# A change to a kernel

A Trainium2 kernel in raw Bass. Each change is traced through the code before it is run; then its result is given, and at the end why.

## The inputs

The reference program's inputs, by name, type and shape:

~~~text
x: float32 [2708, 512]
adj: int32 [2708, 2708]
L0_gnn_w_self: float32 [512, 512]
L0_gnn_w_neigh: float32 [512, 512]
L1_gnn_W_self: float32 [512, 512]
L1_gnn_b_self: float32 [512]
L1_gnn_W_nb: float32 [512, 512]
L1_gnn_b_nb: float32 [512]
L1_gnn_W_comb: float32 [1024, 512]
L1_gnn_b_comb: float32 [512]
L2_gnn_W_nb: float32 [512, 512]
L2_gnn_b_nb: float32 [512]
L2_gnn_W_line: float32 [512, 512]
L2_gnn_b_line: float32 [512]
L3_gnn_W: float32 [8, 512, 64]
L3_gnn_a1: float32 [8, 64]
L3_gnn_a2: float32 [8, 64]
~~~

## The kernel

This version passes the check below. Parts that the changes do not touch are left out, as marked.

~~~python
import concourse.bass as bass
from concourse import mybir
from contextlib import ExitStack
DT = mybir.dt
ALU = mybir.AluOpType
ACT = mybir.ActivationFunctionType
AX = mybir.AxisListType
RMAX = bass.bass_isa.ReduceOp.max
P = 128
N = 2708
D = 512
NT = (N + P - 1) // P
NP = NT * P
TAIL = N - (NT - 1) * P
KT = D // P
H, O = 8, 64
OC = O + 1
MC = 96
PB = D // MC
NB = (NT + PB - 1) // PB
KEEP = 64
EPS = 1e-5
H_SCALE = 2.0 ** 11
W_SCALE = 2.0 ** 8
Y_SCALE = 2.0 ** 8
UNSCALE = 1.0 / (H_SCALE * W_SCALE)
EDGE = 2.0
def pipeline(eng, stages, period=2, begin=None, until=None):
    high, low = max(l for l, _ in stages), min(l for l, _ in stages)
    first, last = period - low, NT - 2 - high
    turns = max(0, (last - first + 1) // period)
    def step(u, base):
        for lead, fn in stages:
            if isinstance(u, int):
                if 0 <= u + lead < NT:
                    fn(u + lead, (u + lead) % period)
            else:
                fn(u + lead, (base + lead) % period)
    for u in range(-high if begin is None else begin, first if until is None else until):
        step(u, u)
    if until is not None:
        return
    if turns > 0:
        with eng.Fori(first, first + (turns - 1) * period + 1, period) as u:
            for k in range(period):
                step(u + k, first + k)
    for u in range(first + turns * period, NT - low):
        step(u, u)
def inner(t, least):
    return not isinstance(t, int) or t >= least
def gnn_program(nc, x_in, adj, w_self0, w_neigh0, w_self1, b_self1, w_nb1, b_nb1, w_comb, b_comb,
                w_nb2, b_nb2, w_line2, b_line2, w3, a1, a2, out):
    ctx = ExitStack()
    with ctx:
        f32, f16, bf16, u8, i32 = DT.float32, DT.float16, DT.bfloat16, DT.uint8, DT.int32
        def sb(name, shape, dt):
            return ctx.enter_context(nc.sbuf_tensor(name, shape, dt))
        sems = {}
        def S(name):
            if name not in sems:
                sems[name] = ctx.enter_context(nc.semaphore(name))
            return sems[name]
        w_parts = nc.dram_tensor("w_parts", [5, P, 2 * KT * D], f16).ap()
        self_rows = nc.dram_tensor("self_rows", [NT, P, D], f32).ap()
        h0_row = nc.dram_tensor("h0_row", [NT, P], f32).ap()
        ratio_rows = nc.dram_tensor("ratio_rows", [H * NT, P], f32).ap()
        ratio_flat = ratio_rows.rearrange("a b -> (a b)")
        V = sb("neigh_code", [P, NT, NP], u8)
        X = sb("residual", [P, NT, D], f32)
        Yr = sb("products", [P, NT * H * OC + MC - OC], f32)
        Z = sb("arena", [P, 14080], f32)
        SMALL = sb("small", [P, 416], f32)
        def carve(region, byte, shape, dt):
            size = {f32: 4, i32: 4, f16: 2, bf16: 2, u8: 1}[dt]
            count = 1
            for n in shape:
                count *= n
            v = region[:, byte // 4: byte // 4 + (count * size + 3) // 4].bitcast(dt)
            if len(shape) == 1:
                return v
            names = "abcd"[:len(shape)]
            return v.rearrange(f"p ({' '.join(names)}) -> p {' '.join(names)}", **dict(zip(names[1:], shape[1:])))
# ... lines 83 to 85 left out
        Y = Yr[:, 0:NT * D].bitcast(f16).rearrange("p (t s n) -> p t s n", s=2, n=D)
# ... lines 87 to 127 left out
        wh_sum = tmpb
        raw = carve(Xf, 0, [5, KT, D], f32)
        a12 = carve(Xf, 40960, [2, D], f32)
        wc = carve(Vf, 0, [2, KT, D], f32)
# ... lines 132 to 145 left out
        has = carve(SMALL, 440, [NT], f32)
# ... lines 147 to 154 left out
        before = carve(SMALL, 1048, [NT + P], bf16)
        tri = carve(SMALL, 1348, [P], bf16)
        PS = ctx.enter_context(nc.psum_tensor("PS", [P, 8, D], f32))
# ... lines 158 to 164 left out
        def everyone(eng, k):
            eng.drain().then_inc(S("phase"), 1)
            eng.wait_ge(S("phase"), 4 * k)
        SPLITS = [(0, 0, 0), (1, 1, 1), (2, 3, 2), (3, 4, 0), (4, 5, 0)]
        MATRIX = [m for _, m, _ in SPLITS]
        MATS = {1: [1, 3], 2: [4, 5], 3: [2]}
        def parts_of(m):
            return Wt[:, 0] if m == 0 else parts[m % 2]
        def rows(k):
            return P if k < NT - 1 else TAIL
        def parity_count(t, s):
            return 8 * (t - s) + 16
        def adj_count(t, s4):
            return 4 * (t - s4) + 16
        def unit(h2, hh, jt):
            return (2 * h2 + hh) * NT + jt
        def head_col(region, h2, hh, jt):
            return region[:, :, :].rearrange("p h t -> p (h t)")[:, bass.ds(unit(h2, hh, jt), 1)]
        def wh_tile(h2, hh, jt):
            return Yr[:, bass.ds(unit(h2, hh, jt) * OC, MC)]
        def heads(eng, work, before=None, extra={}):
            def head(h2, hh):
                n = 2 * h2 + hh
# ... lines 188 to 200 left out
            head(0, 1)
            with eng.Fori(1, H // 2, 1) as h2:
                head(h2, 0)
                head(h2, 1)
            for jt in sorted(extra):
                extra[jt](H - 1)
        def project_dve(dve, l, part="all"):
            b0 = NT * l
            if l >= 2:
                dve.wait_ge(S("g_x"), NT * (l - 2) + 4 if part == "first tiles" else NT * (l - 1))
            def rows_of(t, s):
                return x_stage[:, s, :] if l == 0 else X[:, t, :]
            def add_sums(t, s4):
                dve.wait_ge(S(f"xr{s4}"), adj_count(t, s4))
                dve.scalar_tensor_tensor(tmpa[:, :], biasA[:, :], s_col[:, bass.ds(t, 1)], own0[:, t, :],
                                         ALU.mult, ALU.add).then_inc(S("p_t0"), 1)
            def add_relu(t, s4):
                dve.wait_ge(S("p_t0"), t + 1)
                dve.scalar_tensor_tensor(X[:, t, :], tmpa[:, :], 0.0, X[:, t, :], ALU.max, ALU.add)\
                    .then_inc(S("p_x1"), 1)
            def statistics(t, s4):
                if l == 0:
                    dve.wait_ge(S(f"x{s4}"), adj_count(t, s4))
                if l == 1:
                    dve.wait_ge(S("p_x1"), t + 1)
                dve.memset(spare[:, 0:1], 0.0)
                dve.bn_stats(st6[:, s4 % 2, :], rows_of(t, s4)).then_inc(S("p_st"), 1)
            def variance(t, s4):
                s = s4 % 2
                dve.wait_ge(S("p_st"), b0 + t + 1)
                dve.memset(spare[:, 1:2], 0.0)
                dve.bn_aggr(mv[:, s, :], st6[:, s, :]).then_inc(S("p_mv"), 1)
            def add_eps(t, s4):
                s = s4 % 2
                dve.wait_ge(S("p_mv"), b0 + t + 1)
                dve.tensor_scalar_add(veps[:, s, :], mv[:, s, 1:2], EPS).then_inc(S("p_var"), 1)
            def invert(t, s4):
                s = s4 % 2
                dve.wait_ge(S("p_sd"), b0 + t + 1)
                dve.reciprocal(rs[:, s, :], sd[:, s, :]).then_inc(S("p_rs"), 1)
            def normalise_rows(t, s4):
                s = s4 % 2
                dve.wait_ge(S("p_rs"), b0 + t + 1)
                dve.tensor_scalar(xn[:, s, :], rows_of(t, s4), mv[:, s, 0:1], rs[:, s, :], ALU.subtract, ALU.mult)\
                    .then_inc(S("p_xn"), 1)
                if l == 0:
                    dve.wait_ge(S("p_xn"), t + 1)
                    dve.tensor_scalar(h0col[:, bass.ds(t, 1)], xn[:, s, 0:1], 0.0, 1.0 / H_SCALE, ALU.max, ALU.mult)\
                        .then_inc(S("p_h0"), 1)
            def low_part(t, s4):
                s = s4 % 2
                dve.wait_ge(S("p_hi"), b0 + t + 1)
                if inner(t, 2):
                    dve.wait_ge(S("p_tr"), b0 + t - 1)
                dve.scalar_tensor_tensor(h_lo[:, s, :], xn[:, s, :], 0.0, h_hi[:, s, :], ALU.max, ALU.subtract)\
                    .then_inc(S("p_lo"), 1)
            def results(t, s4):
                s = s4 % 2
                if l in (1, 2) and isinstance(t, int) and t == NT - 1:
                    aggregate_dve(dve, l, "first tiles")
                if l < 3:
                    dve.wait_ge(S("p_mm"), b0 + t + 1)
                if l == 1:
                    if inner(t, 2):
                        dve.wait_ge(S(f"own_out{s}"), parity_count(t, s) - 16)
                    dve.scalar_tensor_tensor(stage[:, s, :], PS[:, 2 + s, :], UNSCALE, biasB[:, :],
                                             ALU.mult, ALU.add).then_inc(S("p_own"), 1)
                if l == 2:
                    if inner(t, 1):
                        dve.wait_ge(S("p_q3"), t)
                    dve.scalar_tensor_tensor(tmpa[:, :], PS[:, 2 + s, :], UNSCALE, biasA[:, :],
                                             ALU.mult, ALU.add).then_inc(S("p_q1"), 1)
                    dve.wait_ge(S("p_q1"), t + 1)
                    dve.scalar_tensor_tensor(tmpb[:, :], tmpa[:, :], 0.01, tmpa[:, :], ALU.mult, ALU.max)\
                        .then_inc(S("p_q2"), 1)
                    dve.wait_ge(S("p_q2"), t + 1)
                    dve.tensor_tensor(X[:, t, :], X[:, t, :], tmpb[:, :], ALU.add).then_inc(S("p_q3"), 1)
                if l == 3:
                    dve.wait_ge(S("p_f"), 2 * t + 2)
                    r = rows(t) if isinstance(t, int) else P
                    if inner(t, 1):
                        dve.wait_ge(S("wh_sum"), t)
                    total = wh_sum.rearrange("p (h o) -> p h o", o=O)
                    dve.tensor_tensor(total[0:r], Wh[0:r, :, t, 0:O], total[0:r], ALU.add).then_inc(S("wh_sum"), 1)
                    return
                dve.wait_ge(S("p_yhi"), b0 - NT + t + 1)
                dve.scalar_tensor_tensor(Y[:, t, 1, :], PS[:, 4 + s, :], Y_SCALE * UNSCALE, Y[:, t, 0, :],
                                         ALU.mult, ALU.subtract).then_inc(S("p_free"), 1)
            if l == 1:
                stages = [(4, add_sums), (3, invert), (4, add_relu), (3, normalise_rows), (4, statistics),
                          (2, low_part), (4, variance), (4, add_eps)]
            else:
                stages = [(4, statistics), (3, invert), (4, variance), (3, normalise_rows), (4, add_eps), (2, low_part)]
            if l > 0:
                stages.append((-2 if l == 3 else -1, results))
            if part == "first tiles":
                pipeline(dve, stages, until=0)
            else:
                pipeline(dve, stages, period=4 if l < 2 else 2, begin=0 if part == "rest" else None)
        def project_act(act, l):
            b0 = NT * l
            def deviation(t, s):
                act.wait_ge(S("p_var"), b0 + t + 1)
                act.activation(sd[:, s, :], veps[:, s, :], ACT.Sqrt, scale=1.0 / H_SCALE ** 2).then_inc(S("p_sd"), 1)
            def high_part(t, s):
                act.wait_ge(S("p_xn"), b0 + t + 1)
                if inner(t, 2):
                    act.wait_ge(S("p_tr"), b0 + t - 1)
                act.activation(h_hi[:, s, :], xn[:, s, :], ACT.Relu).then_inc(S("p_hi"), 1)
            def transposed(t, s):
                act.wait_ge(S("p_tr"), b0 + t + 1)
                if inner(t, 2):
                    act.wait_ge(S("p_mm"), b0 + t - 1)
                act.activation(hT[:, s].rearrange("p a b -> p (a b)"), PS[:, s, :].bitcast(f16), ACT.Copy)\
                    .then_inc(S("p_hT"), 1)
            def results(t, s):
                act.wait_ge(S("p_mm"), b0 + t + 1)
                if l == 0:
                    act.activation(own0[:, t, :], PS[:, 2 + s, :], ACT.Copy, scale=UNSCALE).then_inc(S("p_free"), 1)
                elif l < 3:
                    act.activation(Y[:, t, 0, :], PS[:, 4 + s, :], ACT.Copy, scale=Y_SCALE * UNSCALE)\
                        .then_inc(S("p_yhi"), 1)
                else:
                    act.activation(Wh[:, :, t, 0:O], PS[:, 2 + s, :].rearrange("p (h o) -> p h o", o=O), ACT.Copy,
                                   scale=UNSCALE).then_inc(S("p_f"), 1)
                    act.activation(f1[:, :, bass.ds(t, 1)], PS[:, 4 + s, 0:H].unsqueeze(2), ACT.Copy,
                                   scale=UNSCALE).then_inc(S("p_f"), 1)
                    act.activation(f2[:, :, bass.ds(t, 1)], PS[:, 4 + s, H:2 * H].unsqueeze(2), ACT.Copy,
                                   scale=UNSCALE).then_inc(S("p_free"), 1)
            pipeline(act, [(-1, results), (1, transposed), (4, deviation), (3, high_part)])
        def project_pe(pe, l):
            b0 = NT * l
            if l == 0:
                pe.wait_ge(S("w_lo"), 1)
            else:
                pe.wait_ge(S("wt"), 16 * sum(len(MATS[k]) for k in range(1, l + 1)))
            if l == 3:
                pe.wait_ge(S("fw_lo"), 1)
            def turn(t, s):
                pe.wait_ge(S("p_lo"), b0 + t + 1)
                if inner(t, 2):
                    pe.wait_ge(S("p_hT"), b0 + t - 1)
                for part, h in enumerate((h_hi, h_lo)):
                    for k in range(KT):
                        c = part * KT + k
                        ins = pe.transpose(PS[:, s, :].bitcast(f16)[:, c * P:(c + 1) * P],
                                           h[:, s, k * P:(k + 1) * P], ident_h[:, :])
                ins.then_inc(S("p_tr"), 1)
            def products(t, s):
                pe.wait_ge(S("p_hT"), b0 + t + 1)
                if inner(t, 2):
                    pe.wait_ge(S("p_free"), b0 + t - 1)
                outs = [(PS[:, 2 + s, :], lambda part, k: Wt[:, 0, part, k, :])]
                if l in (1, 2):
                    outs.append((PS[:, 4 + s, :], lambda part, k: Wt[:, 1, part, k, :]))
                if l == 3:
                    outs.append((PS[:, 4 + s, 0:2 * H], lambda part, k: Fw[:, part, k, :]))
                for hpart, wparts in ((0, (0, 1)), (1, (0,))):
                    for k in range(KT):
                        for dst, w in outs:
                            for wpart in wparts:
                                ins = pe.matmul(dst, hT[:, s, hpart * KT + k, :], w(wpart, k),
                                                start=hpart == 0 and k == 0 and wpart == 0,
                                                stop=hpart == 1 and k == KT - 1)
                ins.then_inc(S("p_mm"), 1)
            pipeline(pe, [(1, turn), (0, products)])
        def aggregate_dve(dve, l, part="rest"):
            b0 = NT * (l - 1)
            def neighbours(t, s):
                if inner(t, 2):
                    dve.wait_ge(S("g_mm"), b0 + t - 1)
                dve.tensor_scalar(blk[:, s], V[:, :, bass.ts(t, P)], 2.0, None,
                                  ALU.is_ge if l == 1 else ALU.is_equal).then_inc(S("g_blk"), 1)
                if l == 2:
                    dve.tensor_scalar(V[:, :, bass.ts(t, P)], V[:, :, bass.ts(t, P)], 2.0, None, ALU.is_ge)\
                        .then_inc(S("g_v"), 1)
            def update(t, s):
                if isinstance(t, int) and t == NT - 2:
                    project_dve(dve, l + 1, "first tiles")
                dve.wait_ge(S("g_mm"), b0 + t + 1)
                if inner(t, 1):
                    dve.wait_ge(S("g_x"), b0 + t)
                if l == 1:
                    dve.wait_ge(S(f"own_in{s}"), parity_count(t, s))
                    dve.scalar_tensor_tensor(tmpa[:, :], PS[:, 6 + s, :], rdeg[:, bass.ds(t, 1)], stage[:, s, :],
                                             ALU.mult, ALU.add).then_inc(S("g_t1"), 1)
                    dve.wait_ge(S("g_t1"), b0 + t + 1)
                    dve.scalar_tensor_tensor(X[:, t, :], tmpa[:, :], 0.0, X[:, t, :], ALU.max, ALU.add)\
                        .then_inc(S("g_x"), 1)
                else:
                    dve.scalar_tensor_tensor(tmpa[:, :], PS[:, 6 + s, :], rcnt[:, bass.ds(t, 1)], biasC[:, :],
                                             ALU.mult, ALU.add).then_inc(S("g_t1"), 1)
                    dve.wait_ge(S("g_t1"), b0 + t + 1)
                    dve.scalar_tensor_tensor(tmpb[:, :], tmpa[:, :], 0.01, tmpa[:, :], ALU.mult, ALU.max)\
                        .then_inc(S("g_t2"), 1)
                    dve.wait_ge(S("g_t2"), t + 1)
                    dve.scalar_tensor_tensor(X[:, t, :], tmpb[:, :], has[:, bass.ds(t, 1)], X[:, t, :],
                                             ALU.mult, ALU.add).then_inc(S("g_x"), 1)
            if part == "first tiles":
                pipeline(dve, [(1, neighbours), (-1, update)], until=0)
                return
            if l == 2:
                dve.wait_ge(S("p_q3"), NT)
            pipeline(dve, [(1, neighbours), (-1, update)], begin=0)
        def aggregate_pe(pe, l):
            b0 = NT * (l - 1)
            pe.wait_ge(S("p_free"), NT * (l + 1))
            def aggregate(t, s):
                pe.wait_ge(S("g_blk"), b0 + t + 1)
                if inner(t, 2):
                    pe.wait_ge(S("g_t1"), b0 + t - 1)
                for j in range(NT):
                    for part in range(2):
                        ins = pe.matmul(PS[:, 6 + s, :], blk[:, s, j, :], Y[:, j, part, :],
                                        start=j == 0 and part == 0, stop=j == NT - 1 and part == 1)
                ins.then_inc(S("g_mm"), 1)
            pipeline(pe, [(0, aggregate)])
        by_rows = "(t p) k -> p t k"
        @block.sync
        def _(sp):
            sp.dma_start(raw[:, 0], w_self0.rearrange(by_rows, p=P)).then_inc(S("raw0"), 16)
            def load_x(t, s4):
                if inner(t, 4):
                    sp.wait_ge(S("p_xn"), t - 3)
                if isinstance(t, int) and t == NT - 1:
                    sp.dma_start(x_stage[0:TAIL, s4, :], x_in[t * P:N, :]).then_inc(S(f"x{s4}"), 16)
                else:
                    sp.dma_start(x_stage[:, s4, :], x_in[bass.ts(t, P), :]).then_inc(S(f"x{s4}"), 16)
            pipeline(sp, [(0, load_x)], period=4)
            sp.dma_start(raw[:, 1], w_self1.rearrange(by_rows, p=P)).then_inc(S("raw1"), 16)
            sp.dma_start(wc[:, 0], w_comb[0:D, :].rearrange(by_rows, p=P)).then_inc(S("wc0"), 16)
            with nc.allow_non_contiguous_dma(reason="biases as columns"):
                sp.dma_start(bcol[:, 0, :], b_self1.rearrange("(t p) -> p t", p=P)).then_inc(S("bcol"), 16)
                sp.dma_start(bcol[:, 1, :], b_nb1.rearrange("(t p) -> p t", p=P)).then_inc(S("bcol"), 16)
            sp.dma_start(raw[:, 2], w_nb1.rearrange(by_rows, p=P)).then_inc(S("raw2"), 16)
            sp.dma_start(wc[:, 1], w_comb[D:2 * D, :].rearrange(by_rows, p=P)).then_inc(S("wc1"), 16)
            sp.dma_start(biasB[:, :], b_comb.partition_broadcast(P)).then_inc(S("biasB"), 16)
            sp.dma_start(raw[:, 3], w_line2.rearrange(by_rows, p=P)).then_inc(S("raw3"), 16)
            sp.dma_start(raw[:, 4], w_nb2.rearrange(by_rows, p=P)).then_inc(S("raw4"), 16)
            sp.dma_start(a12[:, 0, :], a1.rearrange("h o -> (h o)").partition_broadcast(P)).then_inc(S("a12"), 16)
            sp.dma_start(a12[:, 1, :], a2.rearrange("h o -> (h o)").partition_broadcast(P)).then_inc(S("a12"), 16)
            sp.wait_ge(S("w_tr"), KT)
            sp.dma_start(raw[:, 0], w_neigh0.rearrange(by_rows, p=P)).then_inc(S("raw0"), 16)
            sp.wait_ge(S("h0_sb"), 1)
            sp.dma_start(h0_row[:, :], h0T[0:NT, :]).then_inc(S("h0_dram"), 16)
            sp.wait_ge(S("h0_dram"), 16)
            sp.dma_start(h0_all[:, :], h0_row.rearrange("a b -> (a b)").partition_broadcast(P)).then_inc(S("h0_all"), 16)
            sp.wait_ge(S("w_tr"), 2 * KT)
            for k in range(KT):
                sp.dma_start(raw[:, 1, k, :].rearrange("p (h o) -> p h o", o=O),
                             w3[:, k * P:(k + 1) * P, :].rearrange("h p o -> p h o")).then_inc(S("raw1"), 16)
            for m in (1, 2, 3):
                sp.wait_ge(S("w_lo"), m + 1)
                sp.dma_start(w_parts[m - 1], parts_of(m).rearrange("p a b c -> p (a b c)"))\
                  .then_inc(S(f"w_out{m % 2}"), 16)
            sp.wait_ge(S("fw32"), 1)
            sp.wait_ge(S("rcols"), 1)
            sp.wait_ge(S("w_tr"), 5 * KT)
            def load_adj(t, s):
                if inner(t, 4):
                    sp.wait_ge(S("b_mask"), t - 3)
                    sp.wait_ge(S("b_rowsum"), t - 3)
                    sp.wait_ge(S("b_s"), t - 3)
                if isinstance(t, int) and t == NT - 1:
                    sp.dma_start(adj_in[0:TAIL, s, :], adj[t * P:N, :]).then_inc(S(f"adj{s}"), 16)
                else:
                    sp.dma_start(adj_in[:, s, :], adj[bass.ts(t, P), :]).then_inc(S(f"adj{s}"), 16)
            pipeline(sp, [(0, load_adj)], period=4)
            sp.wait_ge(S("w_out0"), 32)
            sp.wait_ge(S("w_out1"), 48)
            def load_weights(layer):
                for n, m in enumerate(MATS[layer]):
                    sp.dma_start(Wt[:, n].rearrange("p a b c -> p (a b c)"), w_parts[m - 1]).then_inc(S("wt"), 16)
            sp.wait_ge(S("b_mask"), NT)
            sp.wait_ge(S("x_clear"), 1)
            def load_x1(t, s):
                if inner(t, 4):
                    sp.wait_ge(S("p_x1"), t - 3)
                if isinstance(t, int) and t == NT - 1:
                    sp.dma_start(X[0:TAIL, t, :], x_in[t * P:N, :]).then_inc(S(f"xr{s}"), 16)
                else:
                    sp.dma_start(X[:, t, :], x_in[bass.ts(t, P), :]).then_inc(S(f"xr{s}"), 16)
            def store_own(t, s4):
                s = s4 % 2
                sp.wait_ge(S("p_own"), t + 1)
                sp.dma_start(self_rows[t], stage[:, s, :]).then_inc(S(f"own_out{s}"), 16)
            pipeline(sp, [(6, load_x1), (-1, store_own)], period=4, until=-2)
            sp.wait_ge(S("phase"), 8)
            load_weights(1)
            pipeline(sp, [(6, load_x1), (-1, store_own)], period=4, begin=-2)
            for s in range(2):
                sp.wait_ge(S(f"own_out{s}"), 16 * (NT // 2))
            def load_own(t, s):
                if inner(t, 2):
                    sp.wait_ge(S("g_t1"), t - 1)
                sp.dma_start(stage[:, s, :], self_rows[t]).then_inc(S(f"own_in{s}"), 16)
            sp.wait_ge(S("p_mm"), 2 * NT)
            load_weights(2)
            sp.dma_start(biasA[:, :], b_line2.partition_broadcast(P)).then_inc(S("bias2"), 16)
            sp.dma_start(biasC[:, :], b_nb2.partition_broadcast(P)).then_inc(S("bias2"), 16)
            pipeline(sp, [(0, load_own)])
            sp.wait_ge(S("p_mm"), 3 * NT)
            load_weights(3)
            sp.wait_ge(S("r_sb"), 2)
            sp.dma_start(ratio_rows[0:P, :], rT[:, 0, :]).then_inc(S("r_dram"), 16)
            sp.dma_start(ratio_rows[P:H * NT, :], rT[0:H * NT - P, 1, :]).then_inc(S("r_dram"), 16)
            sp.wait_ge(S("r_dram"), 32)
            def load_ratio(h, first, last):
                sp.dma_start(ratio[h % 2][:, first:last], ratio_flat[h * NP + first:h * NP + last].partition_broadcast(P))\
                  .then_inc(S(f"ratio{h % 2}"), 16)
            load_ratio(0, 0, NP)
            sp.wait_ge(S("x_iso"), 1)
            load_ratio(1, 0, NP - D)
            sp.wait_ge(S("x_iso"), NT)
            load_ratio(1, NP - D, NP)
            for h in range(2, H):
                sp.wait_ge(S("l_relu"), NT * (h - 1))
                load_ratio(h, 0, NP)
            for first, last in ((0, H - 2), (H - 2, H)):
                cols = slice(first * O, last * O)
                sp.wait_ge(S("l_x"), last)
                sp.dma_start(out[0:(NT - 1) * P, cols].rearrange("(t p) c -> p t c", p=P), X[:, 0:NT - 1, cols])\
                  .then_inc(S("out"), 16)
                sp.dma_start(out[(NT - 1) * P:N, cols], X[0:TAIL, NT - 1, cols]).then_inc(S("out"), 16)
            sp.wait_ge(S("out"), 64)
        @block.gpsimd
        def _(pool):
            for m in (ident_f, ident_h, ident_b):
                pool.memset(m[:, :], 0.0).then_inc(S("zeroed"), 1)
            pool.wait_ge(S("zeroed"), 3)
            for m in (ident_f, ident_h, ident_b):
                pool.affine_select(out=m[:, :], in_=m[:, :], compare_op=ALU.not_equal, fill=1.0,
                                   base=0, pattern=[[-1, P]], channel_multiplier=1).then_inc(S("ident"), 1)
            pool.wait_ge(S("p_mm"), NT)
            pool.memset(mask[:, :, N:NP], 0.0).then_inc(S("cst0"), 1)
            pool.memset(before[:, 0:NT], 0.0).then_inc(S("cst0"), 1)
            pool.memset(before[:, NT:NT + P], 1.0 / EDGE).then_inc(S("cst0"), 1)
            pool.memset(tri[:, 0:P], 1.0 / EDGE).then_inc(S("cst0"), 1)
            pool.memset(pick[:, :, :], 0.0).then_inc(S("cst0"), 1)
            pool.wait_ge(S("cst0"), 5)
            pool.affine_select(out=tri[:, 0:P], in_=tri[:, 0:P], compare_op=ALU.is_ge, fill=0.0,
                               base=0, pattern=[[1, P]], channel_multiplier=-1).then_inc(S("cst"), 1)
            pool.affine_select(out=pick[:, :, :], in_=pick[:, :, :], compare_op=ALU.not_equal, fill=1.0,
                               base=0, pattern=[[-1, NT], [0, P]], channel_multiplier=1).then_inc(S("cst"), 1)
            everyone(pool, 1)
            everyone(pool, 2)
            pool.wait_ge(S("fmax"), 2)
            pool.partition_all_reduce(gmax[:, :, :].rearrange("p a b -> p (a b)"),
                                      fmax[:, :, :].rearrange("p a b -> p (a b)"), P, RMAX).then_inc(S("gmax"), 1)
            everyone(pool, 3)
        @block.scalar
        def _(act):
            def weight_act(job, m, product):
                for k in range(KT):
                    act.wait_ge(S("w_tr"), job * KT + k + 1)
                    if k == 0 and job >= 2:
                        act.wait_ge(S("w_lo"), MATRIX[job - 2] + 1)
                    act.activation(wT[:, job % 2, k, :], PS[:, k % 2, :], ACT.Copy).then_inc(S("w_ev"), 1)
                src = wT[:, job % 2]
                if product:
                    for k in range(KT):
                        act.wait_ge(S("w_mm"), (product - 1) * KT + k + 1)
                        if k == 0 and product == 2:
                            act.wait_ge(S("w_lo"), MATRIX[1] + 1)
                        act.activation(wP[:, k, :], PS[:, 2 + k % 2, :], ACT.Copy).then_inc(S("w_pev"), 1)
                    src = wP
                    act.wait_ge(S("w_pev"), product * KT)
                else:
                    act.wait_ge(S("w_ev"), (job + 1) * KT)
                if m >= 3:
                    act.wait_ge(S(f"w_out{m % 2}"), 16 * ((m - 1) // 2))
                act.activation(parts_of(m)[:, 0], src, ACT.Copy, scale=W_SCALE).then_inc(S("w_hi"), 1)
            weight_act(*SPLITS[0])
            project_act(act, 0)
            act.wait_ge(S("h0_ps"), 1)
            act.activation(h0T[0:NT, :], PS[0:NT, 0, 0:P], ACT.Copy).then_inc(S("h0_sb"), 1)
            weight_act(*SPLITS[1])
            act.wait_ge(S("raw1"), 16 + 16 * KT)
            act.activation(parts_of(2)[:, 0], raw[:, 1], ACT.Copy, scale=W_SCALE).then_inc(S("w_hi"), 1)
            for job in SPLITS[2:]:
                weight_act(*job)
            for m in (4, 5):
                act.wait_ge(S("w_lo"), m + 1)
                act.dma_start(w_parts[m - 1], parts_of(m).rearrange("p a b c -> p (a b c)"))\
                   .then_inc(S(f"w_out{m % 2}"), 16)
            act.wait_ge(S("wsum_ps"), 1)
            act.activation(biasA[:, :], PS[:, 6, :], ACT.Copy).then_inc(S("wsum"), 1)
            act.wait_ge(S("fw32"), 1)
            act.activation(Fw[:, 0], fw32[:, :, :], ACT.Copy, scale=W_SCALE).then_inc(S("fw_hi"), 1)
            everyone(act, 1)
            def row_sum(t, s4):
                act.wait_ge(S(f"adj{s4}"), adj_count(t, s4))
                if inner(t, 1):
                    act.wait_ge(S("b_rowsum"), t)
                act.activation(junk_s[:, 0:N], adj_in[:, s4, :], ACT.Copy,
                               accum_out=rowsum[:, bass.ds(t, 1)]).then_inc(S("b_rowsum"), 1)
            def mask_out(t, s4):
                s = s4 % 2
                for g in range(3):
                    n = min(8, NT - 8 * g)
                    act.wait_ge(S("b_tr"), 3 * t + g + 1)
                    if g == 0 and inner(t, 2):
                        act.wait_ge(S("b_code"), 3 * t - 3)
                    act.activation(maskT[:, s, 8 * g:8 * g + n, :].rearrange("p a b -> p (a b)"),
                                   PS[:, g, :].bitcast(bf16)[:, 0:n * P], ACT.Copy, scale=EDGE).then_inc(S("b_maskT"), 1)
            pipeline(act, [(2, row_sum), (1, mask_out)], period=4)
            everyone(act, 2)
            project_act(act, 1)
            project_act(act, 2)
            project_act(act, 3)
            act.wait_ge(S("args"), 1)
            act.activation(rexp[:, :, :], rexp[:, :, :], ACT.Exp).then_inc(S("exps"), 1)
            act.activation(b_exp[:, :, :], barg[:, :, :], ACT.Exp).then_inc(S("exps"), 1)
            act.activation(dexp[:, :, :], dexp[:, :, :], ACT.Exp).then_inc(S("exps"), 1)
            for k in range(2):
                n = P if k == 0 else H * NT - P
                act.wait_ge(S("r_ps"), k + 1)
                act.activation(rT[0:n, k, :], PS[0:n, k, 0:P], ACT.Copy).then_inc(S("r_sb"), 1)
            act.wait_ge(S("mean_lo"), 1)
            act.activation(mean_lo[:, :], mean_lo[:, :], ACT.Exp).then_inc(S("mean_exp"), 1)
            everyone(act, 3)
            def relu(h2, hh, jt, slot):
                back = 2 if hh == 0 and isinstance(jt, int) and jt < 2 else 3
                act.wait_ge(S("prob_free"), unit(h2, hh, jt) + 4 - back)
                act.activation(prob[slot][:, :], ratio[hh][:, :], ACT.Relu,
                               bias=head_col(d_neg, h2, hh, jt), scale=head_col(b_exp, h2, hh, jt)).then_inc(S("l_relu"), 1)
            def elu_exp(n):
                act.wait_ge(S("l_min"), n + 1)
                slab = Wh[:, n, :, 0:O]
                act.activation(slab, slab, ACT.Exp).then_inc(S("l_exp"), 1)
            heads(act, relu, extra={NT - 2: elu_exp},
                  before=lambda h2, hh: act.wait_ge(S(f"ratio{hh}"), 16 * h2 + 16 * (1 + hh)))
        @block.vector
        def _(dve):
            links = [0]
            def link(ins):
                links[0] += 1
                ins.then_inc(S("link"), 1)
                dve.wait_ge(S("link"), links[0])
            def low(m, src):
                dve.wait_ge(S("w_hi"), m + 1)
                dve.scalar_tensor_tensor(parts_of(m)[:, 1].rearrange("p a b -> p (a b)"), src.rearrange("p a b -> p (a b)"),
                                         W_SCALE, parts_of(m)[:, 0].rearrange("p a b -> p (a b)"),
                                         ALU.mult, ALU.subtract).then_inc(S("w_lo"), 1)
            low(0, wT[:, 0])
            project_dve(dve, 0)
            dve.wait_ge(S("bcol"), 32)
            dve.tensor_copy(bcols[:, :, :], bcol[:, 0, :].unsqueeze(2).to_broadcast([P, KT, P])).then_inc(S("bcols"), 1)
            dve.wait_ge(S("w_bias"), 1)
            dve.tensor_copy(bcols[:, :, :], bcol[:, 1, :].unsqueeze(2).to_broadcast([P, KT, P])).then_inc(S("bcols"), 1)
            low(1, wP)
            low(2, raw[:, 1])
            dve.wait_ge(S("a12"), 32)
            dve.wait_ge(S("raw1"), 16 + 16 * KT)
            for a in range(2):
                for k in range(KT):
                    link(dve.tensor_tensor(fw_tmp[:, :], raw[:, 1, k, :], a12[:, a, :], ALU.mult))
                    link(dve.tensor_reduce(fw32[:, k, a * H:(a + 1) * H],
                                           fw_tmp[:, :].rearrange("p (h o) -> p h o", o=O), AX.X, ALU.add))
            dve.sem_inc(S("fw32"), 1)
            dve.wait_ge(S("raw0"), 32)
            link(dve.tensor_reduce(rsum4[:, :], raw[:, 0], AX.X, ALU.add))
            dve.tensor_copy(rcols[:, :, :], rsum4[:, :].unsqueeze(2).to_broadcast([P, KT, P])).then_inc(S("rcols"), 1)
            low(3, wP)
            dve.wait_ge(S("w_bias"), 2)
            dve.wait_ge(S("biasB"), 16)
            dve.scalar_tensor_tensor(biasB[:, :], PS[:, 7, :], 1.0, biasB[:, :], ALU.mult, ALU.add).then_inc(S("bias1"), 1)
            low(4, wT[:, 1])
            low(5, wT[:, 0])
            dve.wait_ge(S("fw_hi"), 1)
            dve.scalar_tensor_tensor(Fw[:, 1], fw32[:, :, :], W_SCALE, Fw[:, 0], ALU.mult, ALU.subtract)\
                .then_inc(S("fw_lo"), 1)
            everyone(dve, 1)
            def neighbour_sum(t, s4):
                if inner(t, 1):
                    dve.wait_ge(S("b_s"), t)
                else:
                    dve.wait_ge(S("h0_all"), 16)
                dve.scalar_tensor_tensor(junk_v[:, 0:N], adj_in[:, s4, :], 1.0, h0_all[:, 0:N], ALU.mult, ALU.mult,
                                         accum_out=s_col[:, bass.ds(t, 1)]).then_inc(S("b_s"), 1)
            def make_mask(t, s4):
                s = s4 % 2
                dve.wait_ge(S(f"adj{s4}"), adj_count(t, s4))
                if inner(t, 2):
                    dve.wait_ge(S("b_tr"), 3 * t - 3)
                dve.tensor_scalar(mask[:, s, 0:N], adj_in[:, s4, :], 0.0, None, ALU.is_gt).then_inc(S("b_mask"), 1)
            def counts_out(t, s4):
                dve.wait_ge(S("b_count"), t + 1)
                dve.tensor_copy(deg[:, bass.ds(t, 1)], PS[:, 7, P:P + 1])
                dve.tensor_scalar_min(carry[:, s4 % 2, :], PS[:, 7, 0:P], KEEP + 1.0).then_inc(S("b_carry"), 1)
            def code_out(t, s4):
                s = s4 % 2
                if not inner(t, 1):
                    dve.wait_ge(S("w_out0"), 32)
                    dve.wait_ge(S("w_out1"), 48)
                for g in range(3):
                    n = min(8, NT - 8 * g)
                    b = 3 + 2 * ((s + g) % 2)
                    dve.wait_ge(S("b_cum"), 3 * t + g + 1)
                    dve.scalar_tensor_tensor(
                        V[:, 8 * g:8 * g + n, bass.ts(t, P)],
                        PSf[:, b * D:b * D + n * P].rearrange("p (a b) -> p a b", b=P),
                        KEEP + 0.5, maskT[:, s, 8 * g:8 * g + n, :], ALU.is_gt, ALU.add)\
                        .then_inc(S("b_code"), 1)
            pipeline(dve, [(0, counts_out), (2, make_mask), (0, code_out), (1, neighbour_sum)], period=4)
            dve.wait_ge(S("b_rowsum"), NT)
            dve.wait_ge(S("b_s"), NT)
            dve.memset(X[:, NT - 1, :], 0.0).then_inc(S("x_clear"), 1)
            dve.wait_ge(S("b_carry"), NT)
            link(dve.scalar_tensor_tensor(s_col[:, :], rowsum[:, :], 0.0, s_col[:, :], ALU.is_gt, ALU.mult))
            link(dve.tensor_scalar(rdeg[:, :], deg[:, :], 1.0, Y_SCALE, ALU.max, ALU.mult))
            link(dve.reciprocal(rdeg[:, :], rdeg[:, :]))
            link(dve.tensor_scalar(rcnt[:, :], deg[:, :], float(KEEP), 1.0, ALU.min, ALU.max))
            link(dve.tensor_scalar(rcnt[:, :], rcnt[:, :], Y_SCALE, None, ALU.mult))
            link(dve.reciprocal(rcnt[:, :], rcnt[:, :]))
            link(dve.tensor_scalar(has[:, :], deg[:, :], 0.0, None, ALU.is_gt))
            link(dve.tensor_scalar(iso[:, :], has[:, :], -1.0, 1.0, ALU.mult, ALU.add))
            everyone(dve, 2)
            project_dve(dve, 1)
            aggregate_dve(dve, 1)
            dve.wait_ge(S("bias2"), 32)
            project_dve(dve, 2, "rest")
            aggregate_dve(dve, 2)
            link(dve.memset(Wh[:, :, :, O:OC], 1.0))
            link(dve.memset(Yr[:, NT * H * OC:NT * H * OC + MC - OC], 0.0))
            link(dve.memset(wh_sum[:, :], 0.0))
            project_dve(dve, 3, "rest")
            dve.wait_ge(S("p_free"), 4 * NT)
            dve.memset(ones_f[:, :], 1.0).then_inc(S("ones"), 1)
            for k, f in enumerate((f1, f2)):
                dve.tensor_reduce(fmax[:, k, :], f[:, :, :], AX.X, ALU.max).then_inc(S("fmax"), 1)
            dve.wait_ge(S("gmax"), 1)
            link(dve.tensor_tensor(zmax[:, :], gmax[:, 0, :], gmax[:, 1, :], ALU.add))
            link(dve.tensor_scalar(guard[:, :], zmax[:, :], 0.8, 0.0, ALU.mult, ALU.max))
            link(dve.tensor_scalar(guard[:, :], guard[:, :], -1.0, 60.0, ALU.mult, ALU.add))
            link(dve.scalar_tensor_tensor(rbias[:, :], gmax[:, 1, :], 0.8, guard[:, :], ALU.mult, ALU.add))
            link(dve.scalar_tensor_tensor(rexp[:, :, :], f1[:, :, :], 0.8,
                                          rbias[:, :].unsqueeze(2).to_broadcast([P, H, NT]), ALU.mult, ALU.add))
            link(dve.tensor_tensor(barg[:, :, :], f2[:, :, :],
                                   gmax[:, 1, :].unsqueeze(2).to_broadcast([P, H, NT]), ALU.subtract))
            link(dve.scalar_tensor_tensor(dexp[:, :, :], barg[:, :, :], 0.2,
                                          guard[:, :].unsqueeze(2).to_broadcast([P, H, NT]), ALU.mult, ALU.add))
            dve.sem_inc(S("args"), 1)
            dve.wait_ge(S("exps"), 3)
            link(dve.tensor_scalar(d_neg[:, :, :], dexp[:, :, :], -1.0, None, ALU.mult))
            dve.wait_ge(S("mean_ps"), 1)
            dve.wait_ge(S("r_ps"), 2)
# ... lines 748 to 753 left out
            def masked(h2, hh, jt, slot):
                dve.wait_ge(S("l_relu"), unit(h2, hh, jt) + 1)
                dve.scalar_tensor_tensor(prob[slot][:, :], prob[slot][:, :], head_col(d_neg, h2, hh, jt),
                                         V[:, jt, :], ALU.subtract, ALU.mult).then_inc(S("l_prob"), 1)
                if isinstance(h2, int) and (h2, hh) == (0, 0):
                    dve.scalar_tensor_tensor(X[:, jt, :], mean_lo[:, :], iso[:, bass.ds(jt, 1)], X[:, jt, :],
                                             ALU.mult, ALU.add).then_inc(S("x_iso"), 1)
            def normalise(n):
                for b in range(NB):
# ... lines 763 to 765 left out
                    if b == 0:
                        dve.wait_ge(S("prob_free"), NT * (n + 1) + 3)
                        if inner(n, 1):
                            dve.wait_ge(S("l_norm"), NB * n)
                    dve.tensor_scalar(den.unsqueeze(2), sums[:, :, O:OC], 1e-37, None, ALU.max)\
                        .then_inc(S("l_den"), 1)
                    dve.wait_ge(S("l_den"), NB * n + b + 1)
# ... lines 773 to 776 left out
            def positive(n):
                dve.wait_ge(S("l_norm"), NB * (n + 1))
                if not inner(n, 1):
                    dve.wait_ge(S("x_iso"), NT)
                slab = Wh[:, n, :, 0:O]
                xh = X[:, :, bass.ts(n, O)]
                dve.scalar_tensor_tensor(xh, slab, 0.0, xh, ALU.max, ALU.add).then_inc(S("l_pos"), 1)
                dve.tensor_scalar(slab, slab, 0.0, None, ALU.min).then_inc(S("l_min"), 1)
            def finish(n):
                dve.wait_ge(S("l_exp"), n + 1)
                dve.wait_ge(S("l_pos"), n + 1)
                xh = X[:, :, bass.ts(n, O)]
                dve.scalar_tensor_tensor(xh, Wh[:, n, :, 0:O], -1.0, xh, ALU.add, ALU.add).then_inc(S("l_x"), 1)
            heads(dve, masked, extra={0: normalise, 2: positive, NT - 2: finish})
        @block.tensor
        def _(pe):
            pe.wait_ge(S("ident"), 3)
            def weight_pe(job, m, product):
                pe.wait_ge(S(f"raw{job}"), 16)
                for k in range(KT):
                    n = job * KT + k
                    if n >= 2:
                        pe.wait_ge(S("w_ev"), n - 1)
                    for o in range(KT):
                        ins = pe.transpose(PS[:, k % 2, o * P:(o + 1) * P], raw[:, job, o, k * P:(k + 1) * P],
                                           ident_f[:, :])
                    ins.then_inc(S("w_tr"), 1)
# ... lines 804 to 832 left out
            def mask_turn(t, s4):
                s = s4 % 2
                pe.wait_ge(S("b_mask"), t + 1)
                for g in range(3):
                    if inner(t, 1):
                        pe.wait_ge(S("b_maskT"), 3 * t - 2 + g)
                    for c in range(min(8, NT - 8 * g)):
                        j = 8 * g + c
                        ins = pe.transpose(PS[:, g, :].bitcast(bf16)[:, c * P:(c + 1) * P],
                                           mask[:, s, j * P:(j + 1) * P], ident_b[:, :])
                    ins.then_inc(S("b_tr"), 1)
            def tile_counts(t, s4):
                s = s4 % 2
                pe.wait_ge(S("b_maskT"), 3 * t + 3)
                if inner(t, 1):
                    pe.wait_ge(S("b_carry"), t)
                for j in range(NT):
                    pe.matmul(PS[:, 7, 0:P], before[:, NT - 1 - j:NT - 1 - j + P], maskT[:, s, j, :],
                              start=j == 0, stop=j == NT - 1)
                for j in range(NT):
                    ins = pe.matmul(PS[:, 7, P:P + 1], maskT[:, s, j, :], before[:, NT:NT + 1],
                                    start=j == 0, stop=j == NT - 1)
                ins.then_inc(S("b_count"), 1)
            def running(t, s4):
                s = s4 % 2
                pe.wait_ge(S("b_carry"), t + 1)
                for g in range(3):
# ... lines 860 to 871 left out
                    ins.then_inc(S("b_cum"), 1)
            pipeline(pe, [(1, mask_turn), (0, tile_counts), (0, running)], period=4)
            everyone(pe, 2)
            project_pe(pe, 1)
# ... lines 876 to 888 left out
            def attend(h2, hh, jt, slot):
                pe.wait_ge(S("l_prob"), unit(h2, hh, jt) + 1)
                for i in range(NT):
                    b, c = i // PB, (i % PB) * MC
                    first = isinstance(jt, int) and jt == 0 and c == 0
                    if first and (not isinstance(h2, int) or 2 * h2 + hh >= 1):
                        pe.wait_ge(S("l_norm"), NB * (2 * h2 + hh - 1) + b + 1)
                    ins = pe.matmul(PS[:, b, c:c + MC], prob[slot][:, i * P:(i + 1) * P], wh_tile(h2, hh, jt),
                                    start=first, stop=False, skip_group_check=True)
                ins.then_inc(S("prob_free"), 1)
            heads(pe, attend)
_INS = ["x", "adj", "L0_gnn_w_self", "L0_gnn_w_neigh", "L1_gnn_W_self", "L1_gnn_b_self", "L1_gnn_W_nb",
        "L1_gnn_b_nb", "L1_gnn_W_comb", "L1_gnn_b_comb", "L2_gnn_W_nb", "L2_gnn_b_nb", "L2_gnn_W_line",
        "L2_gnn_b_line", "L3_gnn_W", "L3_gnn_a1", "L3_gnn_a2"]
def kernel(**inputs):
# ... lines 904 to 908 left out
    for name in _INS:
        a = np.ascontiguousarray(inputs[name])
        arrays[f"in_{name}"] = a
        args.append(nc.dram_tensor(f"in_{name}", a.shape, mybir.dt.from_np(a.dtype), kind="ExternalInput").ap())
    args.append(nc.dram_tensor("out_x", (N, D), mybir.dt.float32, kind="ExternalOutput").ap())
# ... lines 914 to 917 left out
~~~

## The check

Each version is built for the chip and then run in the instruction-level simulator with its race detector on. The run must end, and the outputs must be finite and agree with the reference within bounds. A version can fail by a data race, a semaphore race, a deadlock, NaN or inf, wrong values, a read of memory that it has not written, or a refusal by the build. The simulator fills memory that was never written with NaN and refuses most reads of bytes that still belong to an earlier tile.

## Change 1, to the kernel above

~~~diff
--- before.py
+++ after.py
@@ -293,10 +293,11 @@
                 stages = [(4, statistics), (3, invert), (4, variance), (3, normalise_rows), (4, add_eps), (2, low_part)]
             if l > 0:
                 stages.append((-2 if l == 3 else -1, results))
+            period = 4 if l < 2 else 2
             if part == "first tiles":
-                pipeline(dve, stages, until=0)
+                pipeline(dve, stages, period, until=0)
             else:
-                pipeline(dve, stages, period=4 if l < 2 else 2, begin=0 if part == "rest" else None)
+                pipeline(dve, stages, period, begin=0 if part == "rest" else None)
         def project_act(act, l):
             b0 = NT * l
             def deviation(t, s):
@@ -418,7 +419,6 @@
         by_rows = "(t p) k -> p t k"
         @block.sync
         def _(sp):
-            sp.dma_start(raw[:, 0], w_self0.rearrange(by_rows, p=P)).then_inc(S("raw0"), 16)
             def load_x(t, s4):
                 if inner(t, 4):
                     sp.wait_ge(S("p_xn"), t - 3)
@@ -426,7 +426,9 @@
                     sp.dma_start(x_stage[0:TAIL, s4, :], x_in[t * P:N, :]).then_inc(S(f"x{s4}"), 16)
                 else:
                     sp.dma_start(x_stage[:, s4, :], x_in[bass.ts(t, P), :]).then_inc(S(f"x{s4}"), 16)
-            pipeline(sp, [(0, load_x)], period=4)
+            pipeline(sp, [(0, load_x)], period=4, until=1)
+            sp.dma_start(raw[:, 0], w_self0.rearrange(by_rows, p=P)).then_inc(S("raw0"), 16)
+            pipeline(sp, [(0, load_x)], period=4, begin=1)
             sp.dma_start(raw[:, 1], w_self1.rearrange(by_rows, p=P)).then_inc(S("raw1"), 16)
             sp.dma_start(wc[:, 0], w_comb[0:D, :].rearrange(by_rows, p=P)).then_inc(S("wc0"), 16)
             with nc.allow_non_contiguous_dma(reason="biases as columns"):
@@ -642,8 +644,9 @@
                 dve.scalar_tensor_tensor(parts_of(m)[:, 1].rearrange("p a b -> p (a b)"), src.rearrange("p a b -> p (a b)"),
                                          W_SCALE, parts_of(m)[:, 0].rearrange("p a b -> p (a b)"),
                                          ALU.mult, ALU.subtract).then_inc(S("w_lo"), 1)
+            project_dve(dve, 0, "first tiles")
             low(0, wT[:, 0])
-            project_dve(dve, 0)
+            project_dve(dve, 0, "rest")
             dve.wait_ge(S("bcol"), 32)
             dve.tensor_copy(bcols[:, :, :], bcol[:, 0, :].unsqueeze(2).to_broadcast([P, KT, P])).then_inc(S("bcols"), 1)
             dve.wait_ge(S("w_bias"), 1)
~~~

### Trace

1. Hunks in order.
 - `project_dve`: `period` becomes a local and is passed positionally in both branches. With l=2 or 3 both stay 2, and l=0 "first tiles" now gets 4. The slots of `x_stage`, `st6`, `mv`, `veps`, `xn` and `h_lo` depend on it.
 - SP: the `raw[:, 0]` load (`raw0`) moves behind `load_x(0)`. The x pipeline splits at 1 (`x0`..`x3`).
 - DVE: tile work of layer 0 for u<0 now runs before `low(0, wT[:, 0])`, and the rest runs after it.

2. Period and splits. In `pipeline` the third parameter is `period`, so the positional call is legal. The old "first tiles" calls come from `aggregate_dve` with l+1 = 2 or 3, where the default 2 equals the new value. For layer 0, high=4 and low=2, giving first=2 and last=16. "first tiles" covers u=-4..-1. "rest" covers u=0,1, then Fori at u=2,6,10 (turns = 15//4 = 3), then u=14..19. The union is the old range, with no tile doubled or dropped.

3. SP split. `[(0, load_x)]` starts at u=0. `until=1` issues tile 0 into slot 0. `begin=1` issues 1, 2, 3 and enters Fori at 4, since first=4. Turns = (20-4+1)//4 = 4, so t=4..19, then 20 and 21 follow, with tile 21 taking the TAIL branch in slot 1. `x0` reaches 16 for t=0 and 32 for t=4. `adj_count(4,0)` is 4*4+16 = 32. Load 4 waits `p_xn` >= 1, so the DVE wait for 16 has passed before the next increments of `x0`.

4. `raw0`: is anything reading `raw[:, 0]` too early? `weight_pe` has `pe.wait_ge(S(f"raw{job}"), 16)`. The second `raw0` load still stands behind `w_tr` >= KT, which itself followed that wait. Tiles 0 and `raw[:, 0]` have no wait between them, and had none before. No SP wait precedes the moved DMA, so it is always issued.

5. Does DVE block before `low(0)`? The last step before it is u=-1: statistics(3), invert(2), variance(3), normalise_rows(2), add_eps(3), low_part(1). The needs are `x3` >= 16, `p_sd` >= 3 and `p_hi` >= 2. `low_part` for t=0,1 skips the `p_tr` wait, because `inner(t, 2)` is false for integers below 2.

6. ACT side. `weight_act(0,0,0)` waits on `w_tr` 1..4 and `w_ev` 4; its `w_lo` waits need job >= 2 or product 2. It then increments `w_hi`. `project_act` follows: u=-4 gives deviation(0); u=-3 gives deviation(1), high_part(0); u=-2 gives deviation(2), high_part(1). That is `p_sd`=3 and `p_hi`=2, exactly what step 5 needs. At u=-1 ACT meets transposed(0) first, waiting on `p_tr` >= 1.

7. Is there a cycle through `p_tr`? PE stops in `project_pe` at `pe.wait_ge(S("w_lo"), 1)`. DVE needs nothing from ACT's u=-1, so it finishes the first tiles, passes `w_hi` >= 1, and `low(0)` raises `w_lo`. PE then runs turn(0) with `p_lo` already 2, ACT copies hT and does deviation(3). DVE's u=0 invert(3) waits `p_sd` >= 4, which is now reachable; low_part(2) waits `p_tr` >= 1 and `p_hi` >= 3, also reachable. Had one more step been moved ahead it would have cycled; the cut at 0 is just inside.

8. Inner orders at u=-4..-2: add_eps(0) raises `p_var` to 1 for deviation(0); invert(0) at u=-3 waits `p_sd` 1. normalise_rows(1) at u=-2 raises `p_xn` to 2 for high_part(1). Each producer comes earlier in its queue than the consumer's wait can block it.

9. PSUM. Layer 0 has no DVE `results` stage, so the moved work touches no bank. PE's writes to bank 0 in turn(0) still follow `w_lo`, hence `w_hi` and `w_ev` 4.

10. Aliasing. `low(0)` now reads `wT[:, 0]` and `Wt[:, 0, 0]` after `xn`, `h_hi`, `h_lo`, `sd`, `h0col` are written for the first tiles. If any overlapped `wT` or `Wt`, values or races would break. The carve lines are left out. `Wt` is read by layer 0 products while those buffers are live, so it is disjoint from them. `x_stage` was already filled with no wait on `w_lo`, so it is disjoint from `wT`. For `xn` and `h_hi` against `wT` the printed lines give no proof; `code_out` waits for `w_out0/1` before writing `V`, which places the weight scratch `parts` in `V`, near `wc`. That makes `wT` there plausible.

11. Later waits once implied by `low(0)` being first: SP's loads behind all x tiles require `p_xn` >= 18, reached only after low_part waits on `p_tr`, which need `w_lo`. Nothing is lost there.

12. Weighing: counts, slots and the wait graph close. The riskiest access is the early write of `xn`/`h_hi` before `low(0)` reads `wT[:, 0]`, resting on unseen offsets; the riskiest wait, `p_hi` >= 2, is closed by high_part(1) preceding transposed(0). A pass is forecast.

Verdict before the run: it passes the check (chance of passing: 86 in 100).

### Result

The version passed the check.

## Why change 1 passed

A near version failed with a semaphore race:

~~~text
SemaphoreRace: DVE (I-1757) waits for semaphore $100 x0 >= 24, which can be met part-way through SP (I-71) (incremented it to 32): on hardware the wait may pass before all of it has landed.
~~~

From that version to this one:

~~~diff
--- before.py
+++ after.py
@@ -294,8 +294,9 @@
             if l > 0:
                 stages.append((-2 if l == 3 else -1, results))
+            period = 4 if l < 2 else 2
             if part == "first tiles":
-                pipeline(dve, stages, until=0)
+                pipeline(dve, stages, period, until=0)
             else:
-                pipeline(dve, stages, period=4 if l < 2 else 2, begin=0 if part == "rest" else None)
+                pipeline(dve, stages, period, begin=0 if part == "rest" else None)
         def project_act(act, l):
             b0 = NT * l
~~~

The easiest break was the tile slot in the early call `project_dve(dve, 0, "first tiles")`. SP loads with `period=4`, so tile 2 goes to slot 2 and raises `x2`. `statistics` must use the same slot. The line that keeps this right is `period = 4 if l < 2 else 2`, passed in `pipeline(dve, stages, period, until=0)`.

The near version left that call at `pipeline(dve, stages, until=0)`, with the default `period=2`. Tile 2 then got s4 = 0, and `adj_count(2, 0)` is 4*2+16 = 24. That is the message's `x0 >= 24`. Tile 0 leaves `x0` at 16 and tile 4 raises it to 32, so 24 is met only part-way through a DMA. From the code, that DVE would also have read `x_stage[:, 0, :]` for tile 2, the wrong slot (not run past the race).

The rule is in the message, and the Trainium skill's DMA page agrees: only the full 16 of a DMA means its data has landed. With period 4, tiles 0 to 3 wait for 16 on `x0` to `x3`.

The split also avoids a cycle. The part before `low(0, wT[:, 0])` needs at most `p_sd` 3 and `p_hi` 2, both raised by ACT before `transposed(0)` waits on `p_tr`.

On a chip. No chip run of this version is shown, and a pass in the simulator leaves that open.

The trace in hindsight. The forecast was right. Step 1 decided it (layer 0 "first tiles" gets 4), with step 5's `x3` >= 16; the trace did not work out that period 2 would wait for 24. Steps 5 to 7 close the cycle through `w_lo`, and the run confirms it. One false step: step 1 says the slots of "`st6`, `mv`, `veps`, `xn` and `h_lo` depend on it". They use `s4 % 2`, which equals t % 2 under period 2 or 4; of these slots only that of `x_stage` depends on the period, and so do the choice among `x0` to `x3` and the wait's target. Step 10 rested on left-out carve lines and a guess about where `wT` lies; the pass settles that doubt for the simulator only.

To carry over. When part of a software pipeline is called early through a branch with its own default period, compute slot and semaphore target for each early tile against the loader's period, and check that every wait is a total of whole DMA increments. Then check that no early step needs what the postponed instruction releases.
